# A change to a kernel

A Trainium2 kernel in raw Bass. Each change is traced through the code before it is run; then its result is given, and at the end why.

## The inputs

From the reference program:

~~~python
kernel_name = 'mk_sandwich_d1_jaxref_r4_9863d5'
~~~

The reference program's inputs, by name, type and shape:

~~~text
L0_attn_hidden_states: float32 [2, 2048, 1024]
L0_attn_w_qkv: float32 [1536, 1024]
L0_attn_b_qkv: float32 [1536]
L0_attn_w_dense: float32 [1024, 1024]
L0_attn_b_dense: float32 [1024]
L0_ffn_W_base: float32 [1024, 1024]
L0_ffn_b_base: float32 [1024]
L0_ffn_W_router: float32 [8, 1024]
L0_ffn_A: float32 [8, 16, 1024]
L0_ffn_B: float32 [8, 1024, 16]
~~~

## The kernel

This version passes the check below. Parts that the changes do not touch are left out, as marked.

~~~python
from contextlib import ExitStack
import numpy as np
import concourse.bass as bass
from concourse import mybir
F32 = mybir.dt.float32
F32R = mybir.dt.float32r
BF16 = mybir.dt.bfloat16
ALU = mybir.AluOpType
ACT = mybir.ActivationFunctionType
AX = mybir.AxisListType
P = 128
BATCH, SEQ, HID = 2, 2048, 1024
HEADS, GROUPS = 32, 8
HD = HID // HEADS
QPG = HEADS // GROUPS
EXPERTS, RANK = 8, 16
ER = EXPERTS * RANK
KC = HID // P
TG = 512
NTG = BATCH * SEQ // TG
TPG = TG // P
UPB = SEQ // TG
QK_TILES = GROUPS + GROUPS * HD // P
BLOCK, LOCAL, VERT = 64, 16, 8
BPT = P // BLOCK
LT = LOCAL // BPT
RA = EXPERTS + ER
HALF_COLS = 388
HEAD_COLS = 2 * HALF_COLS
RA_COLS = RA + HID - HEAD_COLS
WA = RA + HID
EPS = 1e-5
SM_SCALE = 1.0 / HD
NEG = -1.0e30
CREDIT = 16
# ... lines 36 to 46 left out
def has_vertical(tile):
    return tile > (VERT - 1) // BPT + LT
def edge_is_vertical(tile):
    return (BPT * (tile - LT) + 2) % VERT == 0
# ... lines 51 to 69 left out
def bank_width(tile, seg):
    width = max_segments(tile)[seg][1]
    return width + BLOCK if seg == 0 and has_vertical(tile) else width
SLOTS = 6
def interleave(steps, chunks):
    LEAD, MARGIN, FIXED_STEP, FIXED_CHUNK = 0.44, 0.017, 150, 130
# ... lines 76 to 85 left out
    both = [(time - now, u, s, slot, True) for time, u, s, slot in places] + [(*p, False) for p in places]
    first, spent, at = [], 0, -1
    taken = []
    for (u, c), width in zip(order, cost):
        time = (spent / sum(cost) - LEAD) * now
        spent += width
        at = next(i for i, p in enumerate(both) if i > at and p[0] >= time and i not in taken)
# ... lines 93 to 114 left out
        at = [i for i, e in enumerate(first) if e[0] == "chunk" and base[e[1]] + e[2] == count]
        first.insert(at[0] if at else len(first), ("row", unit, count))
    return slots, rows, first
def project(nc, x, w_qk, b_qk, w_v, b_v, rope, ident, q_hi, q_lo, k_hi, k_lo, v_out):
    with ExitStack() as ctx:
        sb = lambda name, shape, dt=F32: ctx.enter_context(nc.sbuf_tensor(name, shape, dt))
        ps = lambda name: ctx.enter_context(nc.psum_tensor(name, [P, 512], F32))
        sem = lambda name: ctx.enter_context(nc.semaphore(name))
# ... lines 123 to 168 left out
        def x_tile(n, t):
            return x[bass.ds((n * TPG + t) * P, P), :]
        def table_loads(n, j):
            return (n - j) * 8 + 16
        NORM_AT = [1, 3, 5, 7]
        LOW_AT = [3, 5, 7, 9]
        MOVE_AT = [2, 4, 6, 8]
        V_AT = [3, 6, 9, 9]
        V_OUT = [5, 8, 10, 11]
        V_STORE = [3, 6, 8, 9]
        LAST = NTG - 1
        POOL_SPLITS = (0, 2)
# ... lines 181 to 199 left out
        def normalise(dve, n, t):
            if t == 0:
                dve.wait_ge(rstd_done, n + 2)
            dve.tensor_scalar(xin[:, t, :], xin[:, t, :], mean_var[:, t, 0:1], rstd[:, t:t + 1],
                              ALU.subtract, ALU.mult).then_inc(xn_done, 1)
        def group_rstd(pool, n):
            pool.wait_ge(eps_done, n + 1)
            if isinstance(n, int) and n == 0:
                pool.wait_ge(rstd_done, 1)
            pool.tensor_tensor(rstd, var_eps, minus_half, ALU.pow).then_inc(rstd_done, 1)
        BLOCKS = QK_TILES // 2
        with nc.sbuf_tensor("w_staged", [P, KC, QK_TILES * P + GROUPS * HD], F32) as staged:
# ... lines 212 to 215 left out
            def split_low(eng, i):
                cols, high, low = parts[i]
                eng.wait_ge(w_hi_done, i + 1)
                eng.tensor_tensor(low, staged[:, :, cols], high.bitcast(F32), ALU.subtract)
            with nc.Block() as setup:
                @setup.sync
                def _(sp):
                    sp.dma_start(idn[:], ident).then_inc(consts_in, 16)
                    for t in range(TPG):
                        sp.dma_start(xin[:, t, :], x_tile(0, t)).then_inc(x_in[t], 16)
                    for i in range(BLOCKS):
                        cols = parts[i][0]
                        sp.dma_start(staged[:, :, cols], w_qk[:, cols].rearrange("(k p) n -> p k n", p=P)
                                     ).then_inc(weights_in[i], 16)
                    sp.dma_start(staged[:, :, parts[BLOCKS][0]], w_v.rearrange("(k p) n -> p k n", p=P)
                                 ).then_inc(weights_in[BLOCKS], 16)
                    sp.dma_start(bqk[:], b_qk).then_inc(consts_in, 16)
                    sp.dma_start(bv[:], b_v.partition_broadcast(P)).then_inc(consts_in, 16)
                    sp.dma_start(cos_sin[0][:], rope[0]).then_inc(rope_in[0], 16)
                @setup.gpsimd
                def _(pool):
                    pool.memset(minus_half, -0.5).then_inc(rstd_done, 1)
                    group_rstd(pool, 0)
                    for i in POOL_SPLITS:
                        split_low(pool, i)
                @setup.scalar
                def _(act):
                    for i, (cols, high, _) in enumerate(parts):
                        act.wait_ge(weights_in[i], 16)
                        act.activation(high, staged[:, :, cols], ACT.Copy).then_inc(w_hi_done, 1)
                    act.wait_ge(consts_in, 48)
                @setup.vector
                def _(dve):
                    group_stats(dve, 0)
                    for t in range(TPG):
                        normalise(dve, 0, t)
                    for i in (i for i in range(BLOCKS + 1) if i not in POOL_SPLITS):
                        split_low(dve, i)
# ... lines 254 to 257 left out
        def _(sp):
            for i in range(2):
                sp.sem_inc(qk_stored[i], CREDIT * 4)
                sp.sem_inc(v_stored[i], CREDIT)
            for t in range(TPG):
                sp.wait_ge(tr_done, (t + 1) * 2)
                sp.dma_start(xin[:, t, :], x_tile(1, t)).then_inc(x_in[t], 16)
            def body(n, j, last):
                if not last:
                    sp.dma_start(cos_sin[1 - j][:], rope[bass.ds(n + 1, 1)].rearrange("o p a s -> (o p) a s")
                                 ).then_inc(rope_in[1 - j], 16)
                for r in range(QK_TILES):
                    m = n * QK_TILES + r
                    sp.wait_ge(lo_done, m + 1 + CREDIT)
                    for part, (dq, dk) in ((hi, (q_hi, k_hi)), (lo, (q_lo, k_lo))):
                        if r < GROUPS:
                            dst = dq[bass.ds(n * GROUPS + r, 1)].rearrange("o p s -> (o p) s")
                        else:
                            dst = dk[bass.ds(n * 2 + (r - GROUPS), 1)].rearrange("o p s -> (o p) s")
                        sp.dma_start(dst.bitcast(F32), part[r % 2][:].bitcast(F32)
                                     ).then_inc(qk_stored[r % 2], 16)
                    if r in MOVE_AT and not last and not (isinstance(n, int) and n + 2 > LAST):
                        t = MOVE_AT.index(r)
                        sp.wait_ge(tr_done, ((n + 1) * TPG + t + 1) * 2)
                        sp.dma_start(xin[:, t, :], x_tile(n + 2, t)).then_inc(x_in[t], 16)
                    for t in (t for t in range(TPG) if V_STORE[t] == r):
                        sp.wait_ge(v_done, n * TPG + t + 1 + CREDIT)
                        sp.dma_start(v_out[bass.ds((n * TPG + t) * P, P), :], v_sb[t % 2][:]
                                     ).then_inc(v_stored[t % 2], 16)
            loop_groups(sp, body)
            for i in range(2):
                sp.wait_ge(qk_stored[i], CREDIT * 4 + NTG * QK_TILES * 16)
                sp.wait_ge(v_stored[i], CREDIT + NTG * TPG // 2 * 16)
        @block.gpsimd
        def _(pool):
            pool.sem_inc(sin_done, CREDIT)
            def body(n, j, last):
                pool.wait_ge(rope_in[j], table_loads(n, j))
                if not last:
                    group_rstd(pool, n + 1)
                for r in range(QK_TILES):
                    m = n * QK_TILES + r
                    pool.wait_ge(swap_done, m + 1)
                    pool.tensor_tensor(swapped[r % 2][:], swapped[r % 2][:], cos_sin[j][:, 1, :],
                                       ALU.mult).then_inc(sin_done, 1)
            loop_groups(pool, body)
        @block.scalar
        def _(act):
            act.sem_inc(raw_done, CREDIT)
            def move(n, t, buf):
                for half in range(2):
                    act.wait_ge(tr_done, (n * TPG + t) * 2 + half + 1)
                    act.activation(xt_hi[buf][:, half * 4:half * 4 + 4, t * P:(t + 1) * P],
                                   ps_t[half][:].rearrange("p (k s) -> p k s", k=4),
                                   ACT.Copy).then_inc(xt_hi_done, 1)
            for t in range(TPG):
                move(0, t, 0)
            def body(n, j, last):
                def split_hi(r):
                    m = n * QK_TILES + r
                    act.wait_ge(turned_done, m + 1 + CREDIT)
                    act.wait_ge(qk_stored[r % 2], (n * (QK_TILES // 2) + r // 2) * 32 + CREDIT * 4)
                    act.activation(hi[r % 2][:], with_cos[r % 2][:], ACT.Copy,
                                   scale=SM_SCALE if r < GROUPS else 1.0).then_inc(hi_done, 1)
                for r in range(QK_TILES + 2):
                    if r < QK_TILES:
                        m = n * QK_TILES + r
                        act.wait_ge(qk_done, m + 1)
                        act.wait_ge(cos_done, m - 1 + CREDIT)
                        act.activation(raw[r % 2][:], ps_qk[(j * QK_TILES + r) % 4][:], ACT.Identity,
                                       bias=bqk[:, r:r + 1]).then_inc(raw_done, 1)
                    if r >= 2:
                        split_hi(r - 2)
                    if r in MOVE_AT and not last:
                        move(n + 1, MOVE_AT.index(r), 1 - j)
            loop_groups(act, body)
# ... lines 334 to 391 left out
        def _(pe):
            def transposes(n, t):
                pe.wait_ge(xn_done, n * TPG + t + 1)
                for half in range(2):
                    pe.wait_ge(xt_done, (n * TPG + t - 1) * 2 + half + 1 + CREDIT)
                    for c in range(4):
                        k = half * 4 + c
                        last = pe.transpose(ps_t[half][:, c * P:(c + 1) * P],
                                            xin[:, t, k * P:(k + 1) * P], idn[:])
                    last.then_inc(tr_done, 1)
            for t in range(TPG):
                transposes(0, t)
            def body(n, j, last):
                pe.wait_ge(xt_done, (n + 1) * TPG * 2 + CREDIT)
                for r in range(QK_TILES):
                    m = n * QK_TILES + r
                    pe.wait_ge(raw_done, m - 3 + CREDIT)
                    for k in range(KC):
                        for part, (w, x_t) in enumerate(((wqk_hi, xt_hi), (wqk_hi, xt_lo), (wqk_lo, xt_hi))):
                            mm = pe.matmul(ps_qk[(j * QK_TILES + r) % 4][:], w[:, k, r * P:(r + 1) * P],
                                           x_t[j][:, k, :], start=(k == 0 and part == 0),
                                           stop=(k == KC - 1 and part == 2))
                    mm.then_inc(qk_done, 1)
                    if r in MOVE_AT and not last:
                        transposes(n + 1, MOVE_AT.index(r))
                    for t in (t for t in range(TPG) if V_AT[t] == r):
                        pe.wait_ge(v_done, n * TPG + t - 1 + CREDIT)
                        for k in range(KC):
                            for part, (w, x_t) in enumerate(((wv_hi, xt_hi), (wv_hi, xt_lo), (wv_lo, xt_hi))):
                                mm = pe.matmul(ps_v[t % 2][:, 0:GROUPS * HD],
                                               x_t[j][:, k, t * P:(t + 1) * P], w[:, k, :],
                                               start=(k == 0 and part == 0),
                                               stop=(k == KC - 1 and part == 2))
                        mm.then_inc(vps_done, 1)
            loop_groups(pe, body)
class Context:
    def __init__(self, nc, ctx, o_in, sum_in, inv_dram, wd):
        sb = lambda name, shape: ctx.enter_context(nc.sbuf_tensor(name, shape, F32))
        sem = lambda name: ctx.enter_context(nc.semaphore(name))
# ... lines 431 to 443 left out
        self.hi, self.lo = (ctx.enter_context(nc.sbuf_tensor(f"ctx_{k}", [P, KC, P], F32R)) for k in ("hi", "lo"))
        self.ps_d = ctx.enter_context(nc.psum_tensor("ps_d", [P, HID], F32))
# ... lines 446 to 464 left out
    def divide(self, dve, n, t):
        n, t = n + t // TPG, t % TPG
        i = t % 2
        dve.wait_ge(self.o_loaded[i], (n * 2 + t // 2 + 1) * 16)
        dve.wait_ge(self.inv_loaded[i], (n * 2 + t // 2 + 1) * 64)
        dve.tensor_tensor(self.o[i][:], self.o[i][:], self.inv[i][:], ALU.mult).then_inc(self.divided, 1)
# ... lines 471 to 476 left out
    def low(self, pool, n, t):
        n, i = n + t // TPG, t % 2
        pool.wait_ge(self.hi_done, n * TPG + t % TPG + 1)
        pool.tensor_tensor(self.lo[:], self.o[i][:], self.hi[:].bitcast(F32), ALU.subtract
                           ).then_inc(self.lo_done, 1)
# ... lines 482 to 495 left out
def products(pe, bank, parts, weights, cols, a, z, last):
    for j in range(a, z):
        k, (x_part, w_part) = j // 3, ((0, 0), (0, 1), (1, 0))[j % 3]
        mm = pe.matmul(bank, parts[x_part][:, k, :], weights[w_part][:, k, cols],
                       start=(j == 0), stop=(last and j == 3 * KC - 1))
    return mm
def attend(nc, masks, ident, q_hi, q_lo, k_hi, k_lo, v_in, o_out, sum_out, w_dense, w_all, wd, wa,
           b_dense, b_base, b_lora, rev_index, context):
    assert BATCH * GROUPS // 2 == KC
    STEPS = [steps_of(u) for u in range(UPB)]
    NS = [len(s) for s in STEPS]
    CHUNKS = [[(tl, h, c) for h in range(QPG) for tl in range(TPG)
               for c in range(len(max_segments(u * TPG + tl)))] for u in range(UPB)]
    NCH = [len(c) for c in CHUNKS]
    UNITS = 2 * UPB
# ... lines 511 to 514 left out
    BODY_STEPS, BODY_CHUNKS, BODY_FIXES = step0[-1], chunk0[-1], fix0[-1]
    assert BODY_STEPS % 2 == 0 and all(n % 2 == 0 for n in NCH)
    BODIES = BATCH * GROUPS // 2
    with ExitStack() as ctx:
        sb = lambda name, shape, dt=F32: ctx.enter_context(nc.sbuf_tensor(name, shape, dt))
        ps = lambda name: ctx.enter_context(nc.psum_tensor(name, [P, 512], F32))
        sem = lambda name: ctx.enter_context(nc.semaphore(name))
        kp = [sb(f"kp{i}", [P, SEQ], F32R) for i in range(2)]
        qp = [sb(f"qp{i}", [P, QPG, TG], F32R) for i in range(4)]
        v1 = [sb(f"v1_{i}", [P, SEQ // P, 2 * HD]) for i in range(2)]
# ... lines 525 to 540 left out
        consts_bf = sem("consts_bf")
        ones_set = sem("ones_set")
        q_in = [sem(f"q_in{i}") for i in range(4)]
        k_in = [sem(f"k_in{i}") for i in range(2)]
# ... lines 545 to 548 left out
        neg_done = sem("neg_done")
        rowt_done = sem("rowt_done")
        row_done = sem("row_done")
        scores_done = sem("scores_done")
        exp_done = sem("exp_done")
        fix_done = sem("fix_done")
        pv_done = sem("pv_done")
        o_done = sem("o_done")
        o_stored = [sem(f"o_stored{i}") for i in range(2)]
        w_staged = sem("w_staged")
        w_high = sem("w_high")
        w_low = sem("w_low")
        wa_stored = sem("wa_stored")
        block = ctx.enter_context(nc.Block())
        def body_groups(n):
            b = n >> 2
            if not isinstance(n, int):
                b.max_val = BATCH - 1
            return b, (n & 3) * 2
        def load_q(sp, n, u):
            b, g = body_groups(n)
            blk = (b * UPB + u % UPB) * GROUPS + g + u // UPB
            for part, src in ((0, q_hi), (1, q_hi), (2, q_lo)):
                sp.dma_start(qp[u % 4][part * HD:(part + 1) * HD].bitcast(F32),
                             src[bass.ds(blk, 1)].rearrange("o (h d) s -> (o d) h s", h=QPG).bitcast(F32)
                             ).then_inc(q_in[u % 4], 16)
        def load_k(sp, n, j):
            b, g = body_groups(n)
            for part, src in ((0, k_hi), (1, k_lo), (2, k_hi)):
                sp.dma_start(kp[j][part * HD:(part + 1) * HD].rearrange("d (n s) -> d n s", n=UPB).bitcast(F32),
                             src.rearrange("(n g) d s -> n g d s", g=GROUPS)[bass.ds(b * UPB, UPB), bass.ds(g + j, 1)]
                             .rearrange("n o d s -> (o d) n s").bitcast(F32)
                             ).then_inc(k_in[j], 16)
        def load_v(sp, n, j):
            b, g = body_groups(n)
            sp.dma_start(v1[j][:, :, 0:HD],
                         v_in[bass.ds(b * SEQ, SEQ), bass.ds((g + j) * HD, HD)].rearrange("(t p) d -> p t d", p=P)
                         ).then_inc(v_in_s[j], 16)
        def first_chunk(u):
            return u // UNITS * BODY_CHUNKS + chunk0[u % UNITS]
        slots, rows, first = interleave(STEPS, CHUNKS)
        def chunks_in(u, last):
            return [(w + u - u % UPB, c) for step in slots[u % UPB] for slot in step for w, c in slot
                    if not (last and w + u - u % UPB >= UNITS)]
        def rows_in(u, last):
            ahead = u // UPB * (BODY_CHUNKS // 2)
            return {s: (w + u - u % UPB, count + ahead) for s, (w, count) in rows[u % UPB].items()
                    if not (last and w + u - u % UPB >= UNITS)}
        def loop_bodies(eng, body):
            with eng.Fori(0, BODIES - 1) as n:
                body(n, False)
            body(BODIES - 1, True)
        @block.sync
        def _(sp):
            for i in range(2):
                sp.sem_inc(row_in[i], CREDIT)
                sp.sem_inc(o_stored[i], CREDIT)
            sp.dma_start(idn[:], ident).then_inc(consts_in, 16)
            sp.dma_start(mask_f[:], masks).then_inc(consts_in, 16)
            def stage_weights(n):
                sp.dma_start(staged_d[:], w_dense[bass.ds(n * P, P), :]).then_inc(w_staged, 16)
                sp.dma_start(staged_a[:], w_all[bass.ds(n * P, P), :]).then_inc(w_staged, 16)
            def store_split(n):
                for k in range(2):
                    sp.dma_start(wa[k][bass.ds(n, 1)].rearrange("o p n -> (o p) n").bitcast(F32),
                                 wa_sb[k][:].bitcast(F32)).then_inc(wa_stored, 16)
            def put_row(u, n):
                sp.wait_ge(row_done, n * UNITS + u + 1 + CREDIT)
                sp.dma_start(qp[u % 4][3 * HD:3 * HD + 1].bitcast(F32), max_row[u % 2][:].bitcast(F32)
                             ).then_inc(row_in[u % 2], 16)
            def store_o(n, u):
                sp.wait_ge(o_done, (n * UNITS + u + 1) * 2 + CREDIT)
                b, g = body_groups(n)
                blk = (b * UPB + u % UPB) * GROUPS + g + u // UPB
                for hh in range(2):
                    for dst, first, size in ((o_out, 0, HD), (sum_out, HD, 1)):
                        sp.dma_start(dst[bass.ds(blk, 1)].rearrange("o (i h d) s -> h (o d) i s", i=2, h=2)[hh],
                                     o_sb[u % 2][hh * 2 * HD + first:hh * 2 * HD + first + size]
                                     ).then_inc(o_stored[u % 2], 16)
            load_q(sp, 0, 0)
            load_v(sp, 0, 0)
            load_q(sp, 0, 1)
            load_q(sp, 0, 2)
            load_k(sp, 0, 1)
            load_v(sp, 0, 1)
            for what, unit, _ in first:
                if what == "row":
                    put_row(unit, 0)
            stage_weights(0)
            sp.dma_start(context.bd[:], b_dense.partition_broadcast(P)).then_inc(context.consts_in, 16)
            sp.dma_start(context.bb[:], b_base.partition_broadcast(P)).then_inc(context.consts_in, 16)
            sp.dma_start(context.rev[:], rev_index.partition_broadcast(P)).then_inc(context.consts_in, 16)
            sp.dma_start(context.b_lora[:], b_lora).then_inc(context.consts_in, 16)
            def body(n, last):
                for u in range(UNITS):
                    if not (last and u + 3 >= UNITS):
                        sp.wait_ge(scores_done, (n * BODY_STEPS + step0[u]) * QPG + CREDIT)
                        load_q(sp, n + (u + 3) // UNITS, (u + 3) % UNITS)
                    if u == UPB and not last:
                        sp.wait_ge(pv_done, (n * BODY_STEPS + step0[UPB]) * 2 + CREDIT)
                        load_k(sp, n + 1, 0)
                        load_v(sp, n + 1, 0)
                    if u > 0:
                        store_o(n, u - 1)
                    if last and u == UNITS - 1:
                        sp.wait_ge(context.inverted, 1)
                        sp.dma_start(context.inverse_of[0], context.sums[:]).then_inc(context.inverse_kept, 16)
                        sp.wait_ge(context.inverse_kept, 16)
                        for t in range(2):
                            context.load(sp, 0, t)
                    if last and u == UNITS - 3:
                        for i in range(2):
                            sp.wait_ge(o_stored[i], CREDIT + BODIES // 2 * UNITS // 2 * 64)
                        sp.dma_start(context.sums[:], context.sums_of[0]).then_inc(context.sums_in, 16)
                    if u == UPB - 1:
                        sp.wait_ge(w_low, (n + 1) * 2)
                        store_split(n)
                        if not last:
                            stage_weights(n + 1)
                    for unit, _ in rows_in(u, last).values():
                        put_row(unit, n)
                store_o(n, UNITS - 1)
                if not last:
                    load_k(sp, n + 1, 1)
                    load_v(sp, n + 1, 1)
            loop_bodies(sp, body)
            sp.wait_ge(context.inverse_kept, 16)
            sp.wait_ge(context.consts_in, 64)
            for i in range(2):
                sp.wait_ge(o_stored[i], CREDIT + BODIES * UNITS // 2 * 64)
            sp.wait_ge(wa_stored, CREDIT + BODIES * 32)
        @block.gpsimd
        def _(pool):
            pool.sem_inc(wa_stored, CREDIT)
            for j in range(2):
                pool.memset(v1[j][:, :, HD:2 * HD], 1.0).then_inc(ones_set, 1)
            def split_low(n):
                pool.wait_ge(w_high, n * 2 + 1)
                pool.tensor_tensor(wd[1][:, bass.ds(n, 1), :].rearrange("p o n -> p (o n)"), staged_d[:],
                                   wd[0][:, bass.ds(n, 1), :].rearrange("p o n -> p (o n)").bitcast(F32),
                                   ALU.subtract).then_inc(w_low, 1)
                pool.wait_ge(w_high, n * 2 + 2)
                pool.wait_ge(wa_stored, n * 32 + CREDIT)
                pool.tensor_tensor(wa_sb[1][:], staged_a[:], wa_sb[0][:].bitcast(F32), ALU.subtract
                                   ).then_inc(w_low, 1)
            def body(n, last):
                for u in range(UNITS):
                    for s, (key, start, mid, end) in enumerate(STEPS[u % UPB]):
                        step = step0[u] + s
                        if (u, s) == (1, 1):
                            split_low(n)
                        if (key, start, mid, end) not in fixes[u % UPB]:
                            continue
                        for h in range(QPG):
                            pool.wait_ge(exp_done, (n * BODY_STEPS + step) * QPG + h + 1)
                            pool.sem_inc(passed, 1)
                            p = probs[step % 2][h]
                            if key >= (u % UPB) * TPG:
                                pool.affine_select(out=p[:, start:start + P], in_=p[:, start:start + P],
                                                   compare_op=ALU.is_ge, fill=0.0, base=0,
                                                   pattern=[[1, P]], channel_multiplier=-1
                                                   ).then_inc(fix_done, 1)
                            else:
                                pool.affine_select(out=p[:, mid:end], in_=p[:, mid:end],
                                                   compare_op=ALU.is_ge, fill=0.0, base=-BLOCK,
                                                   pattern=[[0, end - mid]], channel_multiplier=1
                                                   ).then_inc(fix_done, 1)
            loop_bodies(pool, body)
            context.low(pool, 0, 0)
        @block.scalar
        def _(act):
            act.sem_inc(row_done, CREDIT)
            act.sem_inc(o_done, CREDIT)
            load_k(act, 0, 0)
            def row(u, n, bank):
                act.wait_ge(rowt_done, n * UNITS + u + 1)
                act.wait_ge(row_in[u % 2], (n * (UNITS // 2) + u // 2) * 16 + CREDIT)
                act.activation(max_row[u % 2][:], ps_max[bank][0:QPG * TPG, 0:P], ACT.Copy
                               ).then_inc(row_done, 1)
            def out(u, n, i):
                act.wait_ge(pv_done, (n * BODY_STEPS + step0[u + 1]) * 2 - 1 + i + CREDIT)
                if i == 0:
                    act.wait_ge(o_stored[u % 2], (n * (UNITS // 2) + u // 2) * 64 + CREDIT)
                act.activation(o_sb[u % 2][:, i, :], ps_o[i][:], ACT.Copy).then_inc(o_done, 1)
            for what, unit, count in first:
                if what == "row":
                    row(unit, 0, count % 2)
            def split_high(n, which):
                act.wait_ge(w_staged, (n + 1) * 32)
                if which == 0:
                    act.activation(wd[0][:, bass.ds(n, 1), :].rearrange("p o n -> p (o n)"), staged_d[:],
                                   ACT.Copy).then_inc(w_high, 1)
                else:
                    act.wait_ge(wa_stored, n * 32 + CREDIT)
                    act.activation(wa_sb[0][:], staged_a[:], ACT.Copy).then_inc(w_high, 1)
            def body(n, last):
                for u in range(UNITS):
                    turned = rows_in(u, last)
                    for s, (key, start, mid, end) in enumerate(STEPS[u % UPB]):
                        step = step0[u] + s
                        for h in range(QPG):
                            if h % 2 == 0:
                                act.wait_ge(pv_done, (n * BODY_STEPS + step - 2) * 2 + h // 2 + 1 + CREDIT)
                            act.wait_ge(scores_done, (n * BODY_STEPS + step) * QPG + h + 1 + CREDIT)
                            act.activation(probs[step % 2][h][:, start:end], ps_s[h][:, start:end],
                                           ACT.Exp).then_inc(exp_done, 1)
                            if h == 0 and s - 1 in turned:
                                unit, count = turned[s - 1]
                                row(unit, n, count % 2)
                            if u == 1 and s in (1, 2) and h == 1:
                                split_high(n, s - 1)
                            if s == 0 and u > 0 and h % 2:
                                out(u - 1, n, h // 2)
                out(UNITS - 1, n, 0)
                out(UNITS - 1, n, 1)
                if last:
                    context.high(act, 0, 0)
            loop_bodies(act, body)
        @block.vector
        def _(dve):
            dve.sem_inc(reduced, CREDIT)
            dve.sem_inc(neg_done, CREDIT)
            dve.wait_ge(consts_in, 32)
            dve.tensor_copy(idn_bf[:], idn[:]).then_inc(consts_bf, 1)
            dve.tensor_copy(mask_bf[:], mask_f[:]).then_inc(consts_bf, 1)
            for j in range(2):
                dve.memset(kp[j][3 * HD:3 * HD + 1, :].bitcast(F32), 1.0).then_inc(ones_set, 1)
            def maxima(u, n, c):
                if c == 0:
                    dve.wait_ge(neg_done, n * UNITS + u + CREDIT)
                chunk_n = n * BODY_CHUNKS + first_chunk(u)
                tl, h, seg = CHUNKS[u % UPB][c]
                width = bank_width((u % UPB) * TPG + tl, seg)
                dve.wait_ge(chunk_done, chunk_n + c + 1)
                dve.reduce_max(part_max[:, h * TPG + tl, seg:seg + 1], ps_max[c % 2][:, 0:width],
                               AX.X).then_inc(reduced, 1)
                if c == NCH[u % UPB] - 1:
                    n_seg = len(max_segments((u % UPB) * TPG))
                    dve.wait_ge(reduced, chunk_n + c + 1 + CREDIT)
                    dve.wait_ge(row_done, n * UNITS + u - 1 + CREDIT)
                    dve.tensor_reduce(neg_max[u % 2][:], part_max[:, :, 0:n_seg], AX.X, ALU.max,
                                      negate=True).then_inc(neg_done, 1)
            for what, unit, c in first:
                if what == "chunk":
                    maxima(unit, 0, c)
            def body(n, last):
                for u in range(UNITS):
                    for unit, c in chunks_in(u, last):
                        maxima(unit, n, c)
                    if last and u == UNITS - 2:
                        dve.wait_ge(context.sums_in, 16)
                        dve.reciprocal(context.sums[:], context.sums[:]).then_inc(context.inverted, 1)
            loop_bodies(dve, body)
            dve.sem_inc(context.a_done, CREDIT)
            context.divide(dve, 0, 0)
            context.divide(dve, 0, 1)
        @block.tensor
        def _(pe):
            pe.sem_inc(scores_done, CREDIT)
            pe.sem_inc(pv_done, CREDIT)
            def chunk(u, c, n, row_unit):
                tl, h, seg = CHUNKS[u % UPB][c]
                tile = (u % UPB) * TPG + tl
                segs = max_segments(tile)
                start, width = segs[seg]
                k = kp[(u // UPB) % 2]
                bank = ps_max[c % 2]
                if c == 0:
                    pe.wait_ge(q_in[u % 4], n * 96 + (u // 4 + 1) * 48)
                    if u % UPB == 0:
                        pe.wait_ge(k_in[(u // UPB) % 2], n * 48 + (u // UNITS + 1) * 48)
                if row_unit is not None:
                    pe.wait_ge(row_done, n * UNITS + row_unit + 1 + CREDIT)
                pe.wait_ge(reduced, n * BODY_CHUNKS + first_chunk(u) + c - 1 + CREDIT)
                diag = seg == len(segs) - 1
                edge = tile >= LT and seg == 0 and not edge_is_vertical(tile)
                lhs = qp[u % 4][0:3 * HD, h, tl * P:(tl + 1) * P]
                if seg == 0 and has_vertical(tile):
                    vert = (VERT - 1) * BLOCK
                    step = start - vert
                    rhs = k[0:3 * HD, vert:vert + 2 * step].rearrange("p (a b) -> p a b", a=2)[:, :, 0:BLOCK]
                    mm = pe.matmul(bank[:, 0:2 * BLOCK], lhs, rhs, start=True, stop=not edge)
                    at = BLOCK
                else:
                    mm = pe.matmul(bank[:, 0:width], lhs, k[0:3 * HD, start:start + width],
                                   start=True, stop=not (edge or diag))
                    at = 0
                if edge:
                    mm = pe.matmul(bank[:, at:at + BLOCK], idn_bf[:], mask_bf[:, P:P + BLOCK],
                                   start=False, stop=True)
                if diag:
                    mm = pe.matmul(bank[:, width - P:width], idn_bf[:], mask_bf[:, 0:P],
                                   start=False, stop=True)
                mm.then_inc(chunk_done, 1)
            def turn_row(u, n, count, last):
                pe.wait_ge(neg_done, n * UNITS + u + 1 + CREDIT)
                pe.wait_ge(reduced, n * BODY_CHUNKS + (min(count, BODY_CHUNKS + 1) if last else count)
                           - 1 + CREDIT)
                pe.transpose(ps_max[count % 2][0:QPG * TPG, 0:P], neg_max[u % 2][:], idn[:]
                             ).then_inc(rowt_done, 1)
            def scores(u, s, h, n):
                key, start, mid, end = STEPS[u % UPB][s]
                j, step = (u // UPB) % 2, u // UNITS * BODY_STEPS + step0[u % UNITS] + s
                if s == 0:
                    pe.wait_ge(row_in[u % 2], (n * (UNITS // 2) + u // 2 + 1) * 16 + CREDIT)
                if step > 0:
                    pe.wait_ge(exp_done, (n * BODY_STEPS + step - 1) * QPG + h + 1)
                pe.matmul(ps_s[h][:, start:end], kp[j][0:3 * HD + 1, key * P:(key + 1) * P],
                          qp[u % 4][0:3 * HD + 1, h, start:end], start=True, stop=True
                          ).then_inc(scores_done, 1)
            def weigh_v(u, s, h, n):
                key, start, mid, end = STEPS[u % UPB][s]
                if (key, start, mid, end) in fixes[u % UPB]:
                    before = len([x for x in STEPS[u % UPB][:s] if x in fixes[u % UPB]])
                    pe.wait_ge(fix_done, n * BODY_FIXES + fix0[u] + before * QPG + h + 1)
                pe.wait_ge(exp_done, (n * BODY_STEPS + step0[u] + s) * QPG + h + 1)
                if s == 0:
                    if u % UPB == 0:
                        pe.wait_ge(v_in_s[u // UPB], n * 16 + 16)
                    pe.wait_ge(o_done, (n * UNITS + u - 1) * 2 + h // 2 + 1 + CREDIT)
                rows = slice((h % 2) * 2 * HD, (h % 2 + 1) * 2 * HD)
                mm = pe.matmul(ps_o[h // 2][rows, start:end], v1[(u // UPB) % 2][:, key, :],
                               probs[(step0[u] + s) % 2][h][:, start:end],
                               start=(s == 0), stop=(s == NS[u % UPB] - 1), skip_group_check=True,
                               tile_position=(0, (h % 2) * 2 * HD))
                if h % 2:
                    mm.then_inc(pv_done, 1)
            pe.wait_ge(consts_bf, 2)
            row_unit = None
            for what, unit, c in first:
                if what == "row":
                    turn_row(unit, 0, c, False)
                    row_unit = unit
                else:
                    chunk(unit, c, 0, row_unit)
                    row_unit = None
            pe.wait_ge(ones_set, 4)
            for h in range(QPG):
                scores(0, 0, h, 0)
            row_before = row_unit
            def body(n, last):
                row_unit = row_before
                for u in range(UNITS):
                    turned = rows_in(u, last)
                    for s in range(NS[u % UPB]):
                        for half in range(2):
                            for h in (half * 2, half * 2 + 1):
                                if s + 1 < NS[u % UPB]:
                                    scores(u, s + 1, h, n)
                                elif not (last and u + 1 == UNITS):
                                    scores(u + 1, 0, h, n)
                                if h == 0 and s in turned:
                                    row_unit = turned[s][0]
                                    turn_row(row_unit, n, turned[s][1], last)
                                row_unit = chunks(u, slots[u % UPB][s][half * 3 + h % 2], n, last, row_unit)
                            weigh_v(u, s, half * 2, n)
                            weigh_v(u, s, half * 2 + 1, n)
                            row_unit = chunks(u, slots[u % UPB][s][half * 3 + 2], n, last, row_unit)
                assert last or row_unit == row_before
            def chunks(u, some, n, last, row_unit):
                for w, c in some:
                    unit = w + u - u % UPB
                    if not (last and unit >= UNITS):
                        chunk(unit, c, n, row_unit)
                        row_unit = None
                return row_unit
            loop_bodies(pe, body)
            context.dense(pe, 0, 0, 0, 2 * 3 * KC)
def finish(nc, wd, wa_in, x, context, out):
    with ExitStack() as ctx:
        sb = lambda name, shape, dt=F32: ctx.enter_context(nc.sbuf_tensor(name, shape, dt))
        ps = lambda name, width=512: ctx.enter_context(nc.psum_tensor(name, [P, width], F32))
        sem = lambda name: ctx.enter_context(nc.semaphore(name))
        two = lambda name, shape: [sb(f"{name}{i}", shape) for i in range(2)]
        idn, bd, bb, b_lora, rev = context.ident, context.bd, context.bb, context.b_lora, context.rev
        minus_half = sb("minus_half_f", [P, 1])
        wa = [sb(f"wa_{k}", [P, KC, WA], F32R) for k in ("hi", "lo")]
        ps_d, a_done, dense_done = context.ps_d, context.a_done, context.dense_done
        x1 = two("x1_", [P, HID])
        a_sb = sb("a_sb", [P, HID])
        xn2 = sb("xn2", [P, HID])
        x2_hi, x2_lo = sb("x2_hi", [P, KC, P], F32R), sb("x2_lo", [P, KC, P], F32R)
        f_sb = sb("f_sb", [P, HID])
        stats = [two(f"stats{k}_", [P, 2, 6]) for k in range(3)]
        mean_var = [two(f"mean_var{k}_", [P, 2]) for k in range(3)]
        var_eps = [two(f"var_eps{k}_", [P, 1]) for k in range(3)]
        rstd = [two(f"rstd{k}_", [P, 1]) for k in range(3)]
        shift = [two(f"shift{k}_", [P, 1]) for k in range(3)]
        logits, top, first, second = (two(f"{k}_", [P, EXPERTS]) for k in ("logits", "top", "first", "second"))
        score, best = two("score", [P, EXPERTS]), two("best", [P, 1])
        gap, expo, half, w1, w2 = (two(f"{k}_", [P, 1]) for k in ("gap", "expo", "half", "w1", "w2"))
        comb, hw, hw_t = two("comb", [P, EXPERTS]), two("hw", [P, ER]), two("hw_t", [P, P])
        ps_f = ps("ps_f", HID)
        ps_x = [ps(f"ps_x{i}") for i in range(2)]
        ps_ra, ps_h = ps("ps_ra"), ps("ps_h")
        passed = sem("passed_f")
        half_set = sem("half_set")
        x_loaded = [sem(f"x_loaded{i}") for i in range(2)]
        out_stored = sem("out_stored")
        wa_loaded = [sem(f"wa_loaded{i}") for i in range(3)]
        eps_done = [sem(f"eps_done{k}") for k in range(3)]
        rstd_done = [sem(f"rstd_done{k}") for k in range(3)]
        shift_done = [sem(f"shift_done{k}") for k in range(3)]
        y_done = sem("y_done")
        x1_done = sem("x1_done")
        xn2_done = sem("xn2_done")
        x2_turned = sem("x2_turned")
        x2_hi_done = sem("x2_hi_done")
        x2_lo_done = sem("x2_lo_done")
        ra_done = sem("ra_done")
        gap_done = sem("gap_done")
        expo_done = sem("expo_done")
        hw_done = sem("hw_done")
        hwt_turned = sem("hwt_turned")
        hwt_done = sem("hwt_done")
        ffn_done = sem("ffn_done")
        f_done = sem("f_done")
        z_done = sem("z_done")
        out_done = sem("out_done")
        chain = sem("chain")
        chain_first = sem("chain_first")
        NT = NTG * TPG
        def loop_tiles(eng, body):
            with eng.Fori(0, NTG - 1) as n:
                for t in range(TPG):
                    body(n, t, NT)
            for t in range(TPG):
                body(NTG - 1, t, TPG - 1 - t)
        WA_BLOCKS = (slice(0, RA_COLS), slice(RA_COLS, RA_COLS + HALF_COLS), slice(RA_COLS + HALF_COLS, WA))
        block = ctx.enter_context(nc.Block())
        @block.sync
        def _(sp):
            def load_x(n, t):
                n, t = n + t // TPG, t % TPG
                sp.dma_start(x1[t % 2][:], x[bass.ds((n * TPG + t) * P, P), :]).then_inc(x_loaded[t % 2], 16)
            def load_wa(i):
                for k in range(2):
                    sp.dma_start(wa[k][:, :, WA_BLOCKS[i]].bitcast(F32),
                                 wa_in[k][:, :, WA_BLOCKS[i]].rearrange("k p n -> p k n").bitcast(F32)
                                 ).then_inc(wa_loaded[i], 16)
            load_x(0, 0)
            sp.wait_ge(context.lo_done, 1)
            context.load(sp, 0, 2)
            sp.dma_start(context.sums[:], context.sums_of[1]).then_inc(context.sums_in, 16)
            load_wa(0)
            load_x(0, 1)
            sp.wait_ge(wa_loaded[0], 32)
            load_wa(1)
            sp.wait_ge(wa_loaded[1], 32)
            load_wa(2)
            sp.wait_ge(context.inverted, 2)
            sp.dma_start(context.inverse_of[1], context.sums[:]).then_inc(context.inverse_kept, 16)
            sp.wait_ge(context.inverse_kept, 32)
            def body(n, t, rest):
                if rest >= 3:
                    sp.wait_ge(context.lo_done, n * TPG + t + 2)
                    context.load(sp, n, t + 3)
                sp.wait_ge(out_done, n * TPG + t + 1)
                sp.dma_start(out[bass.ds((n * TPG + t) * P, P), :], f_sb[:]).then_inc(out_stored, 16)
                if rest >= 2:
                    load_x(n, t + 2)
            loop_tiles(sp, body)
            sp.wait_ge(out_stored, CREDIT + NT * 16)
        @block.gpsimd
        def _(pool):
            pool.sem_inc(out_stored, CREDIT)
            pool.memset(minus_half[:], -0.5).then_inc(half_set, 1)
            pool.wait_ge(half_set, 1)
            def root(k, n, t):
                n, i = n + t // TPG, t % 2
                pool.wait_ge(eps_done[k], n * TPG + t % TPG + 1)
                pool.tensor_tensor(rstd[k][i][:], var_eps[k][i][:], minus_half[:], ALU.pow
                                   ).then_inc(rstd_done[k], 1)
            context.low(pool, 0, 1)
            root(0, 0, 0)
            root(1, 0, 0)
            def body(n, t, rest):
                if rest >= 2:
                    context.low(pool, n, t + 2)
                if rest >= 1:
                    root(0, n, t + 1)
                    root(1, n, t + 1)
                root(2, n, t)
                pool.wait_ge(z_done, n * TPG + t + 1)
                pool.tensor_tensor(f_sb[:], f_sb[:], x1[t % 2][:], ALU.add).then_inc(out_done, 1)
            loop_tiles(pool, body)
        @block.scalar
        def _(act):
            act.sem_inc(hwt_done, CREDIT)
            def affine(k, buf, n, t, done):
                n, i = n + t // TPG, t % 2
                act.wait_ge(shift_done[k], n * TPG + t % TPG + 1)
                act.activation(buf[:], buf[:], ACT.Identity, bias=shift[k][i][:],
                               scale=rstd[k][i][:]).then_inc(done, 1)
            context.high(act, 0, 1)
            affine(0, a_sb, 0, 0, y_done)
            def body(n, t, rest):
                i = t % 2
                for half_ in range(2):
                    act.wait_ge(x2_turned, (n * TPG + t) * 2 + half_ + 1)
                    act.activation(x2_hi[:, half_ * 4:half_ * 4 + 4, :],
                                   ps_x[half_][:].rearrange("p (k s) -> p k s", k=4), ACT.Copy
                                   ).then_inc(x2_hi_done, 1)
                if rest >= 2:
                    context.high(act, n, t + 2)
                act.wait_ge(gap_done, n * TPG + t + 1)
                act.activation(expo[i][:], gap[i][:], ACT.Exp).then_inc(expo_done, 1)
                act.wait_ge(hwt_turned, n * TPG + t + 1)
                act.activation(hw_t[i][:], ps_h[:, 0:P], ACT.Copy).then_inc(hwt_done, 1)
                if rest >= 1:
                    affine(0, a_sb, n, t + 1, y_done)
                affine(2, f_sb, n, t, z_done)
            loop_tiles(act, body)
        @block.vector
        def _(dve):
            dve.sem_inc(f_done, CREDIT)
            dve.sem_inc(x2_lo_done, CREDIT)
            count = [0]
            def link(ins, n):
                ins.then_inc(chain if n is not None else chain_first, 1)
                count[0] += 1
                if n is None:
                    dve.wait_ge(chain_first, count[0])
                else:
                    dve.wait_ge(chain, n * LINKS_PER_BODY + count[0])
            def norm_stats(k, src, i, n):
                dve.bn_stats(stats[k][i][:, 0, :], src[:, 0:512])
                link(dve.bn_stats(stats[k][i][:, 1, :], src[:, 512:1024]), n)
                dve.sem_inc(passed, 1)
                link(dve.bn_aggr(mean_var[k][i][:], stats[k][i][:].rearrange("p a b -> p (a b)")), n)
                dve.tensor_scalar(var_eps[k][i][:], mean_var[k][i][:, 1:2], EPS, None, ALU.add
                                  ).then_inc(eps_done[k], 1)
            def norm_shift(k, i, tile):
                dve.wait_ge(rstd_done[k], tile + 1)
                dve.scalar_tensor_tensor(shift[k][i][:], mean_var[k][i][:, 0:1], -1.0, rstd[k][i][:],
                                         op0=ALU.mult, op1=ALU.mult).then_inc(shift_done[k], 1)
            def evacuate_dense(n, t):
                n, t = n + t // TPG, t % TPG
                dve.wait_ge(dense_done, n * TPG + t + 1)
                dve.wait_ge(x1_done, n * TPG + t + CREDIT)
                dve.tensor_tensor(a_sb[:], ps_d[:], bd[:], ALU.add).then_inc(a_done, 1)
            def attention_norms(n, t, links):
                n, t = n + t // TPG, t % TPG
                i, tile = t % 2, n * TPG + t
                dve.wait_ge(a_done, tile + 1 + CREDIT)
                norm_stats(0, a_sb, i, links)
                norm_shift(0, i, tile)
                dve.wait_ge(y_done, tile + 1)
                dve.wait_ge(x_loaded[i], (n * 2 + t // 2 + 1) * 16)
                dve.tensor_tensor(x1[i][:], a_sb[:], x1[i][:], ALU.add).then_inc(x1_done, 1)
                dve.wait_ge(x1_done, tile + 1 + CREDIT)
                norm_stats(1, x1[i], i, links)
                dve.wait_ge(rstd_done[1], tile + 1)
                dve.tensor_scalar(xn2[:], x1[i][:], mean_var[1][i][:, 0:1], rstd[1][i][:],
                                  ALU.subtract, ALU.mult).then_inc(xn2_done, 1)
            def router(n, t):
                i = t % 2
                dve.wait_ge(ra_done, n * TPG + t + 1)
                link(dve.tensor_copy(logits[i][:], ps_ra[:, 0:EXPERTS]), n)
                dve.sem_inc(passed, 1)
                link(dve.max(top[i][:], logits[i][:]), n)
                def one_hot(dst, values, value):
                    link(dve.scalar_tensor_tensor(score[i][:], values, value, rev[:],
                                                  op0=ALU.is_equal, op1=ALU.mult), n)
                    link(dve.reduce_max(best[i][:], score[i][:], AX.X), n)
                    link(dve.tensor_scalar(dst[i][:], score[i][:], best[i][:], None, ALU.is_equal), n)
                one_hot(first, logits[i][:], top[i][:, 0:1])
                link(dve.scalar_tensor_tensor(logits[i][:], first[i][:], -3.0e38, logits[i][:],
                                              op0=ALU.mult, op1=ALU.add), n)
                one_hot(second, logits[i][:], top[i][:, 1:2])
                dve.tensor_tensor(gap[i][:], top[i][:, 1:2], top[i][:, 0:1], ALU.subtract
                                  ).then_inc(gap_done, 1)
                dve.wait_ge(expo_done, n * TPG + t + 1)
                link(dve.tensor_scalar(half[i][:], expo[i][:], 1.0, 0.5, ALU.add, ALU.mult), n)
                link(dve.reciprocal(w1[i][:], half[i][:]), n)
                link(dve.tensor_tensor(w2[i][:], w1[i][:], expo[i][:], ALU.mult), n)
                link(dve.tensor_scalar(comb[i][:], first[i][:], w1[i][:], None, ALU.mult), n)
                link(dve.scalar_tensor_tensor(comb[i][:], second[i][:], w2[i][:], comb[i][:],
                                              op0=ALU.mult, op1=ALU.add), n)
                dve.tensor_tensor(hw[i][:].rearrange("p (e r) -> p e r", r=RANK),
                                  ps_ra[:, EXPERTS:EXPERTS + ER].rearrange("p (e r) -> p e r", r=RANK),
                                  comb[i][:].unsqueeze(2).to_broadcast([P, EXPERTS, RANK]),
                                  ALU.mult).then_inc(hw_done, 1)
            def ffn_norm(n, t):
# ... lines 1133 to 1143 left out
            LINKS_PER_BODY = TPG * (3 * 2 + 14)
# ... lines 1145 to 1169 left out
        def _(pe):
            LATE, LATE_HW = 16, 8
            ALL = 3 * KC
            x2_parts = (x2_hi, x2_lo)
            def body(n, t, rest):
                i, tile = t % 2, n * TPG + t
                if rest >= 1:
                    context.dense(pe, n, t + 1, 0, 2 * ALL - LATE)
                pe.wait_ge(xn2_done, tile + 1)
                for half_ in range(2):
                    pe.wait_ge(x2_lo_done, (tile - 1) * 2 + half_ + 1 + CREDIT)
                    for c in range(4):
                        k = half_ * 4 + c
                        mm = pe.transpose(ps_x[half_][:, c * P:(c + 1) * P],
                                          xn2[:, k * P:(k + 1) * P], idn[:])
                    mm.then_inc(x2_turned, 1)
                if rest >= 1:
                    context.dense(pe, n, t + 1, 2 * ALL - LATE, 2 * ALL)
                pe.wait_ge(x2_lo_done, tile * 2 + 2 + CREDIT)
                pe.wait_ge(f_done, tile + CREDIT)
                pe.wait_ge(wa_loaded[0], 32)
                products(pe, ps_ra[:, 0:RA_COLS], x2_parts, wa, WA_BLOCKS[0], 0, ALL, True).then_inc(ra_done, 1)
                pe.wait_ge(wa_loaded[1], 32)
                products(pe, ps_f[:, 0:HALF_COLS], x2_parts, wa, WA_BLOCKS[1], 0, ALL, False)
                pe.wait_ge(wa_loaded[2], 32)
                products(pe, ps_f[:, 512:512 + HALF_COLS], x2_parts, wa, WA_BLOCKS[2], 0, ALL - LATE_HW, False)
                pe.wait_ge(hw_done, tile + 1)
                pe.transpose(ps_h[:, 0:P], hw[i][:], idn[:]).then_inc(hwt_turned, 1)
                products(pe, ps_f[:, 512:512 + HALF_COLS], x2_parts, wa, WA_BLOCKS[2], ALL - LATE_HW, ALL, False)
                pe.wait_ge(hwt_done, tile + 1 + CREDIT)
                for bank, first, width in ((ps_f[:, 0:HALF_COLS], 0, HALF_COLS),
                                           (ps_f[:, 512:512 + HALF_COLS], HALF_COLS, HALF_COLS),
                                           (ps_ra[:, RA:RA_COLS], HEAD_COLS, HID - HEAD_COLS)):
                    mm = pe.matmul(bank, hw_t[i][:], b_lora[:, first:first + width], start=False,
                                   stop=True, skip_group_check=(first == HEAD_COLS))
                mm.then_inc(ffn_done, 1)
            loop_tiles(pe, body)
def build(nc, x, w_qk, b_qk, w_v, b_v, w_dense, b_dense, w_all, b_base, b_lora, rope, ident,
          masks, rev_index, out):
    kept = lambda name, shape, dt: nc.dram_tensor(name, shape, dt, kind="Internal").ap()
# ... lines 1210 to 1218 left out
    with ExitStack() as ctx:
        wd = [ctx.enter_context(nc.sbuf_tensor(f"wd_{k}", [P, KC, HID], F32R)) for k in ("hi", "lo")]
# ... lines 1221 to 1224 left out
def rope_table():
# ... lines 1226 to 1231 left out
    table = np.stack([np.tile(cos.T, (P // HD, 1)), np.tile(sin.T, (P // HD, 1))], axis=1)
    table = table.reshape(P, 2, UPB, TG).transpose(2, 0, 1, 3)
    return np.ascontiguousarray(np.tile(table, (BATCH, 1, 1, 1)).astype(np.float32))
def kernel(L0_attn_hidden_states, L0_attn_w_qkv, L0_attn_b_qkv, L0_attn_w_dense, L0_attn_b_dense,
# ... lines 1236 to 1266 left out
    aps = [nc.dram_tensor(f"{k}_dram", v.shape, F32, kind="ExternalInput").ap() for k, v in given.items()]
    out = nc.dram_tensor("out_dram", [BATCH * SEQ, HID], F32, kind="ExternalOutput").ap()
# ... lines 1269 to 1272 left out
~~~

## The check

Each version is built for the chip and then run in the instruction-level simulator with its race detector on. The run must end, and the outputs must be finite and agree with the reference within bounds. A version can fail by a data race, a semaphore race, a deadlock, NaN or inf, wrong values, a read of memory that it has not written, or a refusal by the build. The simulator fills memory that was never written with NaN and refuses most reads of bytes that still belong to an earlier tile.

## Change 1, to the kernel above

~~~diff
--- before.py
+++ after.py
@@ -682,6 +682,10 @@
             pool.sem_inc(wa_stored, CREDIT)
             for j in range(2):
                 pool.memset(v1[j][:, :, HD:2 * HD], 1.0).then_inc(ones_set, 1)
+            pool.wait_ge(ones_set, 2)
+            for j in range(2):
+                pool.memset(kp[j][3 * HD:3 * HD + 1, :].bitcast(F32), 1.0).then_inc(ones_set, 1)
+            pool.wait_ge(ones_set, 4)
             def split_low(n):
                 pool.wait_ge(w_high, n * 2 + 1)
                 pool.tensor_tensor(wd[1][:, bass.ds(n, 1), :].rearrange("p o n -> p (o n)"), staged_d[:],
@@ -771,8 +775,6 @@
             dve.wait_ge(consts_in, 32)
             dve.tensor_copy(idn_bf[:], idn[:]).then_inc(consts_bf, 1)
             dve.tensor_copy(mask_bf[:], mask_f[:]).then_inc(consts_bf, 1)
-            for j in range(2):
-                dve.memset(kp[j][3 * HD:3 * HD + 1, :].bitcast(F32), 1.0).then_inc(ones_set, 1)
             def maxima(u, n, c):
                 if c == 0:
                     dve.wait_ge(neg_done, n * UNITS + u + CREDIT)
@@ -992,9 +994,7 @@
             sp.dma_start(context.sums[:], context.sums_of[1]).then_inc(context.sums_in, 16)
             load_wa(0)
             load_x(0, 1)
-            sp.wait_ge(wa_loaded[0], 32)
             load_wa(1)
-            sp.wait_ge(wa_loaded[1], 32)
             load_wa(2)
             sp.wait_ge(context.inverted, 2)
             sp.dma_start(context.inverse_of[1], context.sums[:]).then_inc(context.inverse_kept, 16)
~~~

### Trace

1. The diff, hunk by hunk.
 - Attend, gpsimd: after the two `v1` memsets comes `wait_ge(ones_set, 2)`, then two memsets of `kp[j]` row 96 (3*HD, HD = 32), each +1 on `ones_set`, then `wait_ge(ones_set, 4)`.
 - Attend, vector: the same two memsets of row 96 are removed, with their two increments.
 - Finish, sync: the waits on `wa_loaded[0]` and `wa_loaded[1]` between the three `load_wa` calls are removed.

2. Does `ones_set` still count correctly? Before, Pool gave 2 and DVE gave 2. Now Pool gives 2, waits for 2, gives 2 and waits for 4. At the first wait only the two `v1` increments exist, so the value 2 has one meaning. PE's `pe.wait_ge(ones_set, 4)` needs all four increments, whichever order they land in. The total is unchanged and nothing resets it. Closed.

3. Can Pool block here? Its prefix is `sem_inc(wa_stored, CREDIT)` and four memsets that need no other engine. Both waits are met by its own earlier instructions. The first outside wait is `w_high` in `split_low`, or `exp_done` in the fixes, and both follow the ones. PE passes 4, runs `scores(0, 0, h, 0)`, and `exp_done` then moves. There is no cycle.

4. Is the operand legal on Pool? The target is SBUF fp32 through `bitcast(F32)`, one partition starting at 96, a quadrant start, 2048 contiguous elements. The Trainium skill's GPSIMD page lists memset among its operations; PSUM is what it cannot touch, and this is not PSUM. Partition 96 belongs to core 6, and completion requires the write to have drained. The view and value equal those of the removed instruction.

5. Does anything overlap row 96? `load_k` writes `kp[j][part * HD:(part + 1) * HD]` for parts 0, 1, 2, so rows 0 to 95. `chunk` reads `k[0:3 * HD, ...]`, again rows 0 to 95, so the early chunks issued before `ones_set` 4 never touch row 96. `scores` reads `kp[j][0:3 * HD + 1, ...]`; its first call follows the wait for 4. Later bodies reload rows 0 to 95 only, so the ones survive through the last body. `put_row` writes row 96 of `qp`, another tensor. The line `pe.wait_ge(ones_set, 4)` closes this.

6. Did the removed DVE memsets order anything else? They stood after the `idn_bf` and `mask_bf` copies. PE's need for those is met by `pe.wait_ge(consts_bf, 2)`, ahead of the first chunk. The next DVE work, `maxima`, waits on `neg_done` and `chunk_done` and reads `ps_max`. Nothing reads the ones on DVE. Closed.

7. Finish: do the six `wa` DMAs now share anything while in flight? RA = 136, RA_COLS = 136 + 1024 - 776 = 384, WA = 1160. The blocks are 0:384, 384:772 and 772:1160, disjoint, and the hi and lo tensors are separate. Each block has its own semaphore with two DMAs of 16. Only two DMAs feed each one, so 32 is reached only when both have landed fully. The DMA page's warning about two DMAs on one semaphore concerns intermediate values; 32 is the total here.

8. Does a reader lose its guard? The removed waits were on SP. In PE's `body`, `wa_loaded[0]` 32 precedes the ps_ra products, `wa_loaded[1]` 32 the first ps_f bank, `wa_loaded[2]` 32 the second. On tile 0 each holds until its block is present; a middle tile and tile 31 find 32 already there. DMA completion order therefore does not matter.

9. Is the DRAM source ready? Attend ends with `sp.wait_ge(wa_stored, CREDIT + BODIES * 32)`, 16 + 256 = 272, before any `load_wa`. The stores have landed.

10. Did the pacing protect the later SP lines? The store of `context.sums` still waits for `inverted` 2, and SP then waits for `inverse_kept` 32. In the body, `context.load` waits for `lo_done` and `load_x` follows `out_done`. None depends on the removed waits. The second increment of `inverted` lies in lines left out. Descriptors: roughly 128 * 8 runs per DMA over 16 engines, far under 65,535 each.

11. Weighing: no fault was found. The riskiest new access is Pool's write of `kp` row 96 against PE's first `scores`, closed by `pe.wait_ge(ones_set, 4)`. The concurrent `wa` loads are closed by PE's three per-block waits. The forecast is a pass.

Verdict before the run: it passes the check (chance of passing: 94 in 100).

### Result

The version passed the check.

## Why change 1 passed

A near version failed with a data race:

~~~text
RaceCondition: Serialization hazard (Pool instruction with Q7 core 0 writing SBUF partitions 96-111 then Pool instruction with Q7 core 6 writing SBUF partitions 96-111): the earlier instruction is Pool instruction #97 and engine Pool is only synchronized with Pool instructions through #96 when the current instruction issues; two Q7 cores both reading, or both writing, the same 16 SBUF partitions at the same time can corrupt data and hang the Pool engine (seen on trn2 hardware). Make the Pool engine wait for the earlier instruction's completion before it issues the current one.
Earlier instruction:
[cut]
~~~

From that version to this one:

~~~diff
--- before.py
+++ after.py
@@ -682,6 +682,9 @@
             pool.sem_inc(wa_stored, CREDIT)
             for j in range(2):
+                pool.memset(v1[j][:, :, HD:2 * HD], 1.0).then_inc(ones_set, 1)
+            pool.wait_ge(ones_set, 2)
+            for j in range(2):
                 pool.memset(kp[j][3 * HD:3 * HD + 1, :].bitcast(F32), 1.0).then_inc(ones_set, 1)
-                pool.memset(v1[j][:, :, HD:2 * HD], 1.0).then_inc(ones_set, 1)
+            pool.wait_ge(ones_set, 4)
             def split_low(n):
                 pool.wait_ge(w_high, n * 2 + 1)
~~~

The riskiest place is the Pool prefix, where memsets of two different start partitions now follow one another. The rule comes from the near version's message and the settled counting: Q7 cores are counted from the operand's start partition, and two cores writing the same 16 partitions at once can corrupt data or hang Pool. `kp[j][3 * HD:3 * HD + 1, :]` starts at partition 96, so core 0 writes in 96-111. `v1[j][:, :, HD:2 * HD]` starts at 0, so core 6 writes 96-111.

The near version issued `kp[j]`, then `v1[j]`, in each trip with no wait. Its message names core 0, then core 6, with Pool synchronized only through #96 when #97 mattered; likely the `kp[0]` and `v1[0]` memsets.

Here both `v1` memsets come first, and `pool.wait_ge(ones_set, 2)` completes them before core 0 writes row 96. Each pair shares one start, so its members map alike. `pool.wait_ge(ones_set, 4)` then completes the `kp` pair before later Pool work that starts at partition 0. Only Pool feeds `ones_set`, so both counts are exact.

PE's own wait for 4 precedes the first `scores`. In finish, each `wa` block keeps its semaphore and PE's wait for 32. The simulator's pass proves nothing on the chip; that is not run.

The trace in hindsight. The forecast was right, but its reasons missed the main risk. Steps 2 and 3 treated the two Pool waits only as counts and a possible block; no step asked whether two different Q7 cores write partitions 96-111.

Step 4 is false: "Partition 96 belongs to core 6". For the `kp` memset, which starts at 96, it is core 0; core 6 reaches 96-111 in the `v1` memsets.

Step 11 is false only in its choice of the riskiest access: `pe.wait_ge(ones_set, 4)` does close the `kp` write against the first `scores`, but the greater risk, the Pool overlap, is closed by `pool.wait_ge(ones_set, 2)` and Pool's wait for 4.

The finish counts hold: 384, 1160, 32 per block, and 16 + 256 = 272. The result agrees with steps 7 to 9. Step 10 noted a left-out increment of `inverted` but drew nothing from it.

To carry over. When memsets or other compute instructions move to Pool, map each operand's Q7 cores from its start partition, and check that Pool waits for completion between instructions where different cores write or read the same 16 partitions.
